# A change to a kernel

A Trainium2 kernel in raw Bass. Each change is traced through the code before it is run; then its result is given, and at the end why.

## The inputs

From the reference program:

~~~python
kernel_name = 'mk_cond_seq_d2_seqx_r4_7568c9'
~~~

The reference program's inputs, by name, type and shape:

~~~text
x: float32 [128, 64, 256]
cond_1024: float32 [128, 256]
L0_cond_mat_qkv_w: float32 [768, 256]
L0_cond_q_bias: float32 [256]
L0_cond_v_bias: float32 [256]
L0_cond_scale_mul: float32 [1, 16, 1, 1]
L0_cond_proj_w: float32 [256, 256]
L0_cond_proj_b: float32 [256]
L0_cond_ada_w: float32 [1536, 256]
L0_cond_ada_b: float32 [1536]
L0_cond_fc1_w: float32 [1024, 256]
L0_cond_fc1_b: float32 [1024]
L0_cond_fc2_w: float32 [256, 1024]
L0_cond_fc2_b: float32 [256]
L1_cond_norm_g: float32 [256]
L1_cond_norm_b: float32 [256]
L1_cond_Wq: float32 [256, 256]
L1_cond_bq: float32 [256]
L1_cond_Wk: float32 [256, 256]
L1_cond_bk: float32 [256]
L1_cond_Wv: float32 [256, 256]
L1_cond_bv: float32 [256]
L1_cond_emb_W: float32 [256, 512]
L1_cond_emb_b: float32 [512]
L1_cond_sn_g: float32 [256]
L1_cond_sn_b: float32 [256]
L1_cond_out_W: float32 [256, 256]
L1_cond_out_b: float32 [256]
~~~

## The kernel

This version passes the check below. Parts that the changes do not touch are left out, as marked.

~~~python
import math
from contextlib import ExitStack
import numpy as np
import concourse.bass as bass
from concourse import mybir
ALU = mybir.AluOpType
ACT = mybir.ActivationFunctionType
F32 = mybir.dt.float32
BF16 = mybir.dt.bfloat16
X_AXIS = mybir.AxisListType.X
P = 128
B, L, C = 128, 64, 256
H = 16
HD = C // H
D_FF = 1024
NC_ = C // P
SEQ = P // L
TILES = B // SEQ
UNROLL = 4
GROUPS = TILES // UNROLL
HPC = P // HD
G_ = HPC // 2
HI, LO = 0, 1
X_PARTS = (0, 1, 4, GROUPS)
LOG_100 = math.log(100.0)
LN2 = math.log(2.0)
class Tile:
    def __init__(self, j, u, unroll=UNROLL):
        self.j, self.u = j + u // unroll, u % unroll
        self.n = self.j * unroll + self.u
    def slot(self, slots):
        return self.u % slots
    def since(self, slots, each=1):
        if isinstance(self.n, int) and self.n < slots:
            return None
        return (self.n + 1 - slots) * each
    def rows(self, x):
        return x[:, bass.ds(self.j, 1), self.u]
def pipeline(eng, stages, tiles=TILES, unroll=UNROLL, reach=4):
    deepest = max(lag for lag, _ in stages)
    ahead = min(lag for lag, _ in stages)
    first = -(-(deepest + reach) // unroll)
    last = tiles // unroll + ahead // unroll
    def step(j, u, known):
        for lag, stage in stages:
            if known and not 0 <= unroll * j + u - lag < tiles:
                continue
            stage(Tile(j, u - lag, unroll))
    for s in range(unroll * (ahead // unroll), unroll * first):
        step(0, s, True)
    with eng.Fori(first, last) as j:
        for u in range(unroll):
            step(j, u, False)
    for s in range(unroll * last, tiles + deepest):
        step(0, s, True)
def condition_kernel(nc, x, cond, qkv_w, q_bias, v_bias, scale_mul, proj_w, proj_b, ada_w, ada_b,
                     fc1_w, fc1_b, fc2_w, fc2_b, norm_g, norm_b, wq, bq, wk, bk, wv, bv,
                     emb_w, emb_b, sn_g, sn_b, out_w, out_b, out):
    with ExitStack() as ctx:
        m = Shared(nc, ctx)
        setup(nc, m, x, cond, qkv_w, q_bias, v_bias, scale_mul, proj_w, proj_b, ada_w, ada_b,
              fc1_w, fc1_b, fc2_w, fc2_b, norm_g, norm_b, wq, bq, wk, bk, wv, bv,
              emb_w, emb_b, sn_g, sn_b, out_w, out_b)
        attention_pass(nc, m, x)
        feed_forward_pass(nc, m, fc2_w)
        linear_pass(nc, m, cond, out)
class Shared:
    def __init__(self, nc, ctx):
        def sb(name, shape, dt):
            return ctx.enter_context(nc.sbuf_tensor(name, shape, dt))
        self.x_all = sb("x_all", [P, GROUPS, UNROLL, C], F32)
        self.ident = sb("ident", [P, P], F32)
        self.minus_half = sb("minus_half", [P, UNROLL], F32)
        self.eps_norm3 = sb("eps_norm3", [P, 1], F32)
        self.eps_ln = sb("eps_ln", [P, 1], F32)
        self.scale1, self.shift1, self.scale2, self.shift2, self.scale3, self.shift3 = (
            sb(n, [P, NC_, B], F32) for n in ("scale1", "shift1", "scale2", "shift2", "scale3", "shift3"))
        self.gammas = nc.dram_tensor("gammas", [B, 2 * C], F32, kind="Internal").ap()
        self.w_qkv = sb("w_qkv", [P, NC_, 3 * C], F32)
        self.w_proj = sb("w_proj", [P, NC_, C], F32)
        self.w_fc1 = sb("w_fc1", [P, 2, NC_, D_FF], BF16)
        self.w_fc2 = sb("w_fc2", [P, 2, D_FF // P, C], BF16)
        self.w_qv3 = sb("w_qv3", [P, NC_, 2 * C], F32)
        self.w_k3 = sb("w_k3", [P, NC_, C], F32)
        self.w_out3 = sb("w_out3", [P, NC_, C], F32)
        self.fc1_full = sb("fc1_full", [P, NC_, D_FF], F32)
        self.x_here = [ctx.enter_context(nc.semaphore(f"x_here{i}")) for i in range(3)]
        self.ff_here = ctx.enter_context(nc.semaphore("ff_here"))
        self.linear_here = ctx.enter_context(nc.semaphore("linear_here"))
        self.b_qkv = sb("b_qkv", [P, 3 * C], F32)
        self.b_proj = sb("b_proj", [P, C], F32)
        self.b_fc2 = sb("b_fc2", [P, C], F32)
        self.b_qv3 = sb("b_qv3", [P, 2 * C], F32)
        self.b_out3 = sb("b_out3", [P, C], F32)
        self.b_fc1 = sb("b_fc1", [P, D_FF // P], F32)
        self.b_k3 = sb("b_k3", [P, NC_], F32)
        self.g_norm3 = sb("g_norm3", [P, NC_], F32)
        self.b_norm3 = sb("b_norm3", [P, NC_], F32)
        self.norm_weight = sb("norm_weight", [P, 2 * H], F32)
        self.log_256 = sb("log_256", [P, 1], F32)
        self.minus_shift = sb("minus_shift", [P, 1], F32)
        self.same_head = sb("same_head", [P, P], F32)
def setup(nc, m, x, cond, qkv_w, q_bias, v_bias, scale_mul, proj_w, proj_b, ada_w, ada_b,
          fc1_w, fc1_b, fc2_w, fc2_b, norm_g, norm_b, wq, bq, wk, bk, wv, bv,
          emb_w, emb_b, sn_g, sn_b, out_w, out_b):
    chunked = "(c p) n -> p c n"
    with ExitStack() as ctx:
        def sb(name, shape, dt=F32):
            return ctx.enter_context(nc.sbuf_tensor(name, shape, dt))
        def sem(name):
            return ctx.enter_context(nc.semaphore(name))
        cond_sb = sb("cond_sb", [P, C])
        cond_act = sb("cond_act", [P, C])
        cond_t = sb("cond_t", [P, NC_, B])
        w_ada = sb("w_ada", [P, NC_, 6 * C])
        w_emb = sb("w_emb", [P, NC_, 2 * C])
        b_ada_row = sb("b_ada_row", [P, 2 * C])
        b_ada = sb("b_ada", [P, 6 * NC_])
# ... lines 119 to 128 left out
        ps = [ctx.enter_context(nc.psum_tensor(f"set_ps{i}", [P, 512], F32)) for i in range(6)]
        cond_here = sem("cond_here")
        heads_here = sem("heads_here")
        ada_here = sem("ada_here")
        emb_here = sem("emb_here")
        attention_here = sem("attention_here")
        silu_done = sem("silu_done")
        exp_done = sem("exp_done")
# ... lines 137 to 144 left out
        gammas_stored = sem("gammas_stored")
        block = ctx.enter_context(nc.Block())
        def row(a):
            return a[None, :].to_broadcast([P, a.shape[0]])
        def column(a):
            return a.rearrange("(k p) -> p k", p=P)
        def load(eng, loads, signal):
            for to, source in loads:
                eng.dma_start(to, source, allow_slow_non_contiguous=True).then_inc(signal, 16)
        @block.sync
        def _(sp):
            load(sp, [(cond_sb[:], cond)], cond_here)
            load(sp, [(w_ada[:], ada_w.rearrange(chunked, p=P))], ada_here)
            load(sp, [(m.x_all[:, X_PARTS[0]:X_PARTS[1]], x_tiles(x)[:, X_PARTS[0]:X_PARTS[1]])], m.x_here[0])
            load(sp, [(m.w_qkv[:], qkv_w.rearrange(chunked, p=P))], attention_here)
            load(sp, [(w_emb[:], emb_w.rearrange(chunked, p=P))], emb_here)
            load(sp, [(m.w_proj[:], proj_w.rearrange(chunked, p=P))], attention_here)
            sp.wait_ge(gammas_made, 1)
            sp.dma_start(m.gammas, gamma_rows[:]).then_inc(gammas_stored, 16)
            sp.wait_ge(gammas_stored, 16)
            sp.wait_ge(attention_here, 16 * 5)
        @block.scalar
        def _(act):
            load(act, [(head_scale[:], scale_mul.rearrange("a h b c -> (a b c) h").to_broadcast([P, H]))], heads_here)
            load(act, [(b_ada_row[:], row(ada_b[0:2 * C])), (b_ada[:], column(ada_b))], ada_here)
            load(act, [(b_emb[:], column(emb_b)), (g_sn[:], column(sn_g)), (b_sn[:], column(sn_b))], emb_here)
            load(act, [(m.b_qkv[:, 0:C], row(q_bias)), (m.b_qkv[:, 2 * C:3 * C], row(v_bias)), (m.b_proj[:], row(proj_b))],
                 attention_here)
            act.wait_ge(cond_here, 16)
            act.activation(cond_act[:], cond_sb[:], ACT.Silu).then_inc(silu_done, 1)
            load(act, [(m.b_fc1[:], column(fc1_b)), (m.b_fc2[:], row(fc2_b))], m.ff_here)
            load(act, [(m.b_qv3[:, 0:C], row(bq)), (m.b_qv3[:, C:2 * C], row(bv)), (m.b_out3[:], row(out_b)),
                       (m.b_k3[:], column(bk)), (m.g_norm3[:], column(norm_g)), (m.b_norm3[:], column(norm_b))],
                 m.linear_here)
            act.wait_ge(heads_made, 1)
            act.activation(head_exp[:], head_scale[:], ACT.Exp).then_inc(exp_done, 1)
            act.wait_ge(consts_made, 8)
            act.activation(m.norm_weight[:, 0:H], head_scale[:], ACT.Exp, scale=-2.0)
            act.wait_ge(emb_here, 16 * 4)
            for i in (1, 2):
                part = slice(X_PARTS[i], X_PARTS[i + 1])
                load(act, [(m.x_all[:, part], x_tiles(x)[:, part])], m.x_here[i])
            load(act, [(m.fc1_full[:], fc1_w.rearrange(chunked, p=P))], m.ff_here)
            load(act, [(m.w_qv3[:, :, 0:C], wq.rearrange(chunked, p=P)), (m.w_qv3[:, :, C:2 * C], wv.rearrange(chunked, p=P)),
                      (m.w_k3[:], wk.rearrange(chunked, p=P)), (m.w_out3[:], out_w.rearrange(chunked, p=P))],
                 m.linear_here)
        @block.gpsimd
        def _(pool):
            pool.memset(m.ident[:], 0.0).then_inc(consts_made, 1)
            pool.memset(m.minus_half[:], -0.5).then_inc(consts_made, 1)
            pool.memset(m.b_qkv[:, C:2 * C], 0.0).then_inc(consts_made, 1)
            pool.memset(m.log_256[:], 8 * LN2).then_inc(consts_made, 1)
            pool.memset(m.norm_weight[:], 1.0).then_inc(consts_made, 1)
            pool.memset(m.eps_norm3[:], 1e-5).then_inc(consts_made, 1)
            pool.memset(m.eps_ln[:], 1e-6).then_inc(consts_made, 1)
            pool.memset(m.same_head[:], 1.0).then_inc(consts_made, 1)
            pool.wait_ge(consts_made, 8)
            pool.affine_select(out=m.ident[:], in_=m.ident[:], compare_op=ALU.not_equal, fill=1.0, base=0,
                               pattern=[[-1, P]], channel_multiplier=1).then_inc(consts_made, 1)
            pool.affine_select(out=band[:].rearrange("p (h e) -> p h e", e=HD),
                               in_=m.same_head[:].rearrange("p (h e) -> p h e", e=HD), compare_op=ALU.is_ge, fill=0.0,
                               base=0, pattern=[[-HD, HPC], [0, HD]], channel_multiplier=1).then_inc(consts_made, 1)
            pool.wait_ge(consts_made, 10)
            pool.affine_select(out=m.same_head[:].rearrange("p (h e) -> p h e", e=HD),
                               in_=band[:].rearrange("p (h e) -> p h e", e=HD), compare_op=ALU.is_ge, fill=0.0,
                               base=HD - 1, pattern=[[HD, HPC], [0, HD]], channel_multiplier=-1).then_inc(consts_made, 1)
            pool.wait_ge(consts_made, 11)
        @block.tensor
        def _(pe):
            pe.wait_ge(consts_made, 9)
            pe.wait_ge(silu_done, 1)
            for c in range(NC_):
                last = pe.transpose(ps[0][:, c * P:(c + 1) * P], cond_act[:, c * P:(c + 1) * P], m.ident[:])
            last.then_inc(transposed, 1)
            pe.wait_ge(cond_t_made, 1)
            pe.wait_ge(ada_here, 16 * 3)
            for c in range(NC_):
                last = pe.matmul(ps[1][:, :], cond_t[:, c, :], w_ada[:, c, 0:2 * C], start=(c == 0), stop=(c == NC_ - 1))
            last.then_inc(products, 1)
            for k in range(8):
                for c in range(NC_):
                    last = pe.matmul(ps[2 + k // 4][:, (k % 4) * B:(k % 4 + 1) * B],
                                     w_ada[:, c, 2 * C + k * P:2 * C + (k + 1) * P], cond_t[:, c, :],
                                     start=(c == 0), stop=(c == NC_ - 1))
            last.then_inc(products, 1)
            pe.wait_ge(emb_here, 16 * 4)
            for k in range(4):
                for c in range(NC_):
                    last = pe.matmul(ps[4][:, k * B:(k + 1) * B], w_emb[:, c, k * P:(k + 1) * P], cond_t[:, c, :],
                                     start=(c == 0), stop=(c == NC_ - 1))
            last.then_inc(products, 1)
        @block.vector
        def _(dve):
            dve.wait_ge(heads_here, 16)
            dve.tensor_scalar(head_scale[:], head_scale[:], LOG_100, None, ALU.min).then_inc(heads_made, 1)
            dve.wait_ge(heads_made, 1)
            dve.wait_ge(exp_done, 1)
            dve.tensor_reduce(top[:], head_exp[:], X_AXIS, ALU.max).then_inc(heads_made, 1)
            dve.wait_ge(heads_made, 2)
            dve.tensor_scalar(top[:], top[:], -80.0, 0.0, ALU.add, ALU.max).then_inc(heads_made, 1)
            dve.wait_ge(heads_made, 3)
            dve.tensor_scalar(m.minus_shift[:], top[:], -1.0, None, ALU.mult)
            dve.wait_ge(transposed, 1)
            dve.tensor_copy(cond_t[:], ps[0][:, 0:NC_ * B].rearrange("p (c b) -> p c b", c=NC_)).then_inc(cond_t_made, 1)
            dve.wait_ge(ada_here, 16 * 3)
            dve.wait_ge(products, 1)
            dve.tensor_tensor(gamma_rows[:], ps[1][:], b_ada_row[:], ALU.add).then_inc(gammas_made, 1)
            dve.wait_ge(products, 2)
            for k, (to, one) in enumerate(((m.scale1, 1.0), (m.scale2, 1.0), (m.shift1, 0.0), (m.shift2, 0.0))):
                for c in range(NC_):
                    i = k * NC_ + c
                    dve.tensor_scalar(to[:, c, :], ps[2 + i // 4][:, (i % 4) * B:(i % 4 + 1) * B],
                                      b_ada[:, 2 * NC_ + i:2 * NC_ + i + 1], one, ALU.add, ALU.add)
            dve.wait_ge(emb_here, 16 * 4)
            dve.tensor_scalar(b_sn_half[:], b_sn[:], 0.5, None, ALU.mult).then_inc(b_halved, 1)
            dve.wait_ge(products, 3)
            for c in range(NC_):
                dve.tensor_scalar(scale_plus[:, c, :], ps[4][:, c * B:(c + 1) * B], b_emb[:, c:c + 1], 1.0,
                                  ALU.add, ALU.add).then_inc(modulations, 1)
                dve.tensor_scalar(m.shift3[:, c, :], ps[4][:, (NC_ + c) * B:(NC_ + c + 1) * B],
                                  b_emb[:, NC_ + c:NC_ + c + 1], 0.5, ALU.add, ALU.mult).then_inc(modulations, 1)
            dve.wait_ge(modulations, 4)
            dve.wait_ge(b_halved, 1)
            for c in range(NC_):
                dve.tensor_scalar(m.scale3[:, c, :], scale_plus[:, c, :], g_sn[:, c:c + 1], 0.5, ALU.mult, ALU.mult)
                dve.scalar_tensor_tensor(m.shift3[:, c, :], scale_plus[:, c, :], b_sn_half[:, c:c + 1], m.shift3[:, c, :],
                                         ALU.mult, ALU.add)
def x_tiles(x):
    return x.rearrange("(j u s) l c -> (s l) j u c", s=SEQ, u=UNROLL)
def reuse(eng, sem, tile, slots, each=1):
    count = tile.since(slots, each)
    if count is not None:
        eng.wait_ge(sem, count)
def bank_free(eng, sem, tile, offset, each=1):
    n = tile.n + offset
    if isinstance(n, int):
        if n < 0:
            return
        n = min(n, TILES - 1)
    eng.wait_ge(sem, (n + 1) * each)
def attention_pass(nc, m, x):
    PAIRS = H // 2
    VW = HD + 1
    with ExitStack() as ctx:
        def sb(name, shape, dt=F32, slots=2):
            return [ctx.enter_context(nc.sbuf_tensor(f"{name}{i}", shape, dt)) for i in range(slots)]
        def sem(name):
            return ctx.enter_context(nc.semaphore(name))
        stats = sb("stats", [P, 6])
        mean_var = sb("mean_var", [P, 2], F32, 4)
        rstd = sb("rstd", [P, 1], F32, 4)
        x_hat = sb("x_hat", [P, C])
        x1_t = sb("x1_t", [P, NC_, P])
        qk = sb("qk", [P, 2 * C], F32, 4)
        v_full = sb("v_full", [P, C], F32, 4)
        v_split = sb("v_split", [P, 2, PAIRS, 2, HD], BF16)
# ... lines 301 to 315 left out
        ps_x = ctx.enter_context(nc.psum_tensor("ps_x", [P, 512], F32))
        ps_qk = ctx.enter_context(nc.psum_tensor("ps_qk", [P, 512], F32))
        ps_v = ctx.enter_context(nc.psum_tensor("ps_v", [P, 512], F32))
        ps_qkt = ctx.enter_context(nc.psum_tensor("ps_qkt", [P, 512], F32))
        ps_s = ctx.enter_context(nc.psum_tensor("ps_s", [P, SEQ, PAIRS, L], F32))
        ps_o = ctx.enter_context(nc.psum_tensor("ps_o", [P, SEQ, 512], F32))
# ... lines 322 to 367 left out
        block = ctx.enter_context(nc.Block())
        gamma1 = m.gammas.rearrange("(j u s) n -> s j u n", s=SEQ, u=UNROLL)
        @block.sync
        def _(sp):
            def load_gain(t):
                if isinstance(t.n, int):
                    reuse(sp, branch_gained, t, 4)
                for s in range(SEQ):
                    source = gamma1[s:s + 1, bass.ds(t.j, 1), t.u, 0:C]
                    sp.dma_start(gain[t.slot(4)][s * L:(s + 1) * L, :],
                                 source.rearrange("s j n -> (s j) n").to_broadcast([L, C])
                                 ).then_inc(gain_here[t.slot(4)], 16)
            def place_k(t):
                if t.since(2) is None:
                    sp.wait_ge(k_cleared, 2)
                sp.wait_ge(qk_lo_made, t.n + 1)
                a = t.slot(2)
                for g in range(G_):
                    for r in range(2):
                        rows = slice((2 * g + r) * HD, (2 * g + r + 1) * HD)
                        sp.dma_start(
                            k_pairs[a][rows, :, :, :, g, r, :].rearrange("p a c s k -> p (a c s) k"),
                            qk_t[a][rows, 1].rearrange("p a c (s k) -> p (a c s) k", s=SEQ)
                        ).then_inc(k_pairs_here[a], 16)
            pipeline(sp, [(4, place_k), (8, load_gain)])
            sp.wait_ge(x_updated, TILES)
            sp.wait_ge(m.ff_here, 16 * 3)
        @block.gpsimd
        def _(pool):
            for a in range(4):
                pool.memset(v_pairs[a][:], 0.0).then_inc(cleared, 1)
            pool.wait_ge(cleared, 4)
            for a in range(4):
                for r in range(2):
                    pool.memset(v_pairs[a][r * L:(r + 1) * L, :, HI, r, :, HD:VW], 1.0).then_inc(ones_set, 1)
            pool.wait_ge(ones_set, 8)
            def rstd_of(t):
                a = t.slot(2)
                reuse(pool, x_hat_made, t, 4)
                pool.wait_ge(mean_made, t.n + 1)
                pool.tensor_tensor(rstd[t.slot(4)][:], mean_var[t.slot(4)][:, 1:2], m.eps_ln[:], ALU.add).then_inc(var_eps_made, 1)
                pool.wait_ge(var_eps_made, t.n + 1)
                pool.tensor_tensor(rstd[t.slot(4)][:], rstd[t.slot(4)][:], m.minus_half[:, 0:1], ALU.pow).then_inc(rstd_made, 1)
            def normalise(t):
                a = t.slot(2)
                pool.wait_ge(factors_made, t.n + 1)
                reuse(pool, qk_turned, t, 2)
                pool.tensor_tensor(heads(qk_hat[a][:]), heads(qk[t.slot(4)][:]), over_channels(factors[a][:]), ALU.mult
                                   ).then_inc(qk_hat_made, 1)
            def update(t):
                a = t.slot(2)
                pool.wait_ge(branch_made, t.n + 1)
                pool.wait_ge(gain_here[t.slot(4)], (t.j + 1) * 16 * SEQ)
                pool.tensor_tensor(branch[a][:], branch[a][:], gain[t.slot(4)][:], ALU.mult).then_inc(branch_gained, 1)
            def add(t):
                a = t.slot(2)
                pool.wait_ge(branch_gained, t.n + 1)
                pool.tensor_tensor(t.rows(m.x_all), t.rows(m.x_all), branch[a][:, None, :], ALU.add
                                   ).then_inc(x_updated, 1)
            def split_fc1(t):
                if isinstance(t.n, int) and t.n == TILES - 1:
                    pool.wait_ge(fc1_hi_made, 1)
                    pool.tensor_tensor(m.w_fc1[:, LO], m.fc1_full[:], m.w_fc1[:, HI], ALU.subtract)
            def e_lo(t):
                a = t.slot(2)
                pool.wait_ge(exp_made, t.n + 1)
                reuse(pool, pv_done, t, 2)
                pool.tensor_tensor(flat(e_split[a][:, LO]), flat(e_full[a][:]), flat(e_split[a][:, HI]), ALU.subtract
                                   ).then_inc(e_lo_made, 1)
            pipeline(pool, [(4, normalise), (1, rstd_of), (10, update), (10, add), (6, e_lo), (7, split_fc1)])
        @block.scalar
        def _(act):
            def modulate_second(t):
                a = t.slot(2)
                act.wait_ge(x1_made, t.n + 1)
                reuse(act, qkv_done, t, 2)
                for s in range(SEQ):
                    act.activation(x1_t[a][:, 1, s * L:(s + 1) * L], ps_xt[:, P + s * L:P + (s + 1) * L], ACT.Identity,
                                   bias=by_seq(m.shift1, 1, t, s), scale=by_seq(m.scale1, 1, t, s)
                                   ).then_inc(x1_second, 1)
            def square(t):
                a = t.slot(2)
                act.wait_ge(qk_biased, t.n + 1)
                reuse(act, norms_made, t, 2)
                act.activation(squares[a][:], qk[t.slot(4)][:], ACT.Square).then_inc(squared, 1)
            def v_hi(t):
                a = t.slot(2)
                act.wait_ge(v_biased, t.n + 1)
                reuse(act, v_placed, t, 2)
                act.activation(v_split[a][:, HI].rearrange("p k r e -> p (k r e)"), v_full[t.slot(4)][:], ACT.Copy
                               ).then_inc(v_hi_made, 1)
            def logs(t):
                a = t.slot(2)
                act.wait_ge(norms_weighted, t.n + 1)
                reuse(act, factors_made, t, 2)
                act.activation(log_norms[a][:], norms[a][:], ACT.Ln, scale=65536.0).then_inc(logs_made, 1)
            def factor(t):
                a = t.slot(2)
                act.wait_ge(logs_made, t.n + 1)
                reuse(act, qk_hat_made, t, 2)
                act.activation(factors[a][:], log_norms[a][:], ACT.Exp, bias=m.log_256[:], scale=-0.5).then_inc(factors_made, 1)
            def qk_hi(t):
                a = t.slot(2)
                act.wait_ge(qk_turned, t.n + 1)
                reuse(act, scores_done, t, 2)
                act.activation(qk_t[a][:, :, HI].rearrange("p w c k -> p w (c k)"),
                               ps_qkt[:, :].rearrange("p (w k) -> p w k", w=2), ACT.Copy).then_inc(qk_hi_made, 1)
            def split_fc1(t):
                if isinstance(t.n, int) and t.n == TILES - 1:
                    act.wait_ge(m.ff_here, 16 * 3)
                    act.activation(m.w_fc1[:, HI], m.fc1_full[:], ACT.Copy).then_inc(fc1_hi_made, 1)
            def high_exponentials(t):
                a = t.slot(2)
                act.wait_ge(scores_done, t.n + 1)
                reuse(act, pv_done, t, 2)
                act.activation(flat(e_split[a][:, HI]), flat(ps_s[:]), ACT.Exp, bias=m.minus_shift[:])
            def full_exponentials(t):
                a = t.slot(2)
                reuse(act, e_lo_made, t, 2)
                act.activation(flat(e_full[a][:]), flat(ps_s[:]), ACT.Exp, bias=m.minus_shift[:]).then_inc(exp_made, 1)
            def o_copy(t):
                a = t.slot(2)
                act.wait_ge(o_turned, t.n + 1)
                reuse(act, proj_done, t, 2)
                act.activation(o_t[a][:].rearrange("p c k -> p (c k)"), ps_ot, ACT.Copy).then_inc(o_t_made, 1)
            act.preload_act_table_set("natural_log_exp_and_others")
            pipeline(act, [(3, square), (6, high_exponentials), (2, modulate_second), (4, split_fc1), (4, qk_hi),
                           (6, full_exponentials), (3, logs), (3, factor), (4, v_hi), (8, o_copy)])
        @block.tensor
        def _(pe):
# ... lines 498 to 548 left out
            def qkv(t):
# ... lines 550 to 558 left out
                for c in range(NC_):
                    last = pe.matmul(ps_vv, x1_t[a][:, c, :], m.w_qkv[:, c, 2 * C:3 * C], start=(c == 0), stop=(c == NC_ - 1))
                last.then_inc(qkv_done, 1)
            def turn_x(t):
# ... lines 563 to 568 left out
                last.then_inc(x_hat_t, 1)
            pipeline(pe, [(6, scores), (4, turn_qk), (9, project), (7, probs_v), (8, turn_o), (2, qkv), (1, turn_x)])
        @block.vector
        def _(dve):
# ... lines 573 to 580 left out
            def modulate(t):
# ... lines 582 to 584 left out
                for s in range(SEQ):
                    at = slice(s * L, (s + 1) * L)
                    last = dve.tensor_scalar(x1_t[a][:, 0, at], ps_xt[:, at], by_seq(m.scale1, 0, t, s),
                                             by_seq(m.shift1, 0, t, s), ALU.mult, ALU.add)
                last.then_inc(x1_made, 1)
            def residual(t):
                a = t.slot(2)
                dve.wait_ge(proj_done, t.n + 1)
                reuse(dve, x_updated, t, 2)
                dve.tensor_tensor(branch[a][:], ps_y, m.b_proj[:], ALU.add).then_inc(branch_made, 1)
# ... lines 595 to 601 left out
            def place_v(t):
                a = t.slot(2)
                dve.wait_ge(v_lo_made, t.n + 1)
                reuse(dve, pv_done, t, 4)
                if isinstance(t.n, int) and t.n < 4:
                    dve.wait_ge(cleared, 4)
                for s in range(SEQ):
# ... lines 609 to 612 left out
            def outputs(t):
                a = t.slot(2)
                dve.wait_ge(pv_done, t.n + 1)
                dve.reciprocal(inv_sum[a][:], o_blocks[:, :, :, 0, :, HD]).then_inc(sums_inverted, 1)
                dve.wait_ge(sums_inverted, t.n + 1)
                reuse(dve, o_turned, t, 2)
                for g in range(2):
                    for s in range(SEQ):
                        to = o_full[a][s * L:(s + 1) * L, :].rearrange("p (k g r e) -> p k g r e", g=2, r=2, e=HD)[:, :, g]
                        last = dve.tensor_tensor(
                            to, o_blocks[g * L:(g + 1) * L, s, :, g, :, 0:HD],
                            inv_sum[a][g * L:(g + 1) * L, s, :, :, None].to_broadcast([L, PAIRS // 2, 2, HD]), ALU.mult)
                last.then_inc(o_made, 1)
            def statistics(t):
                a = t.slot(2)
                if isinstance(t.n, int) and t.n in (0, UNROLL, 2 * UNROLL):
                    dve.wait_ge(m.x_here[t.n // UNROLL], 16)
                if not isinstance(t.n, int) or t.n:
                    dve.wait_ge(stats_made, t.n)
                reuse(dve, mean_made, t, 2)
                reuse(dve, x_hat_made, t, 4)
                dve.bn_stats(stats[a][:], t.rows(m.x_all).rearrange("p j n -> p (j n)")).then_inc(stats_made, 1)
            def aggregate(t):
                a = t.slot(2)
                if t.n is TILES - 1:
                    dve.wait_ge(stats_made, TILES)
                    dve.wait_ge(x_hat_made, TILES - 4)
                dve.bn_aggr(mean_var[t.slot(4)][:], stats[a][:]).then_inc(mean_made, 1)
            def qk_lo(t):
# ... lines 642 to 646 left out
            def hat(t):
                a = t.slot(2)
                dve.wait_ge(rstd_made, t.n + 1)
                reuse(dve, x_hat_t, t, 2)
                dve.tensor_scalar(x_hat[a][:, None, :], t.rows(m.x_all), mean_var[t.slot(4)][:, 0:1], rstd[t.slot(4)][:],
                                  ALU.subtract, ALU.mult).then_inc(x_hat_made, 1)
            def biases(t):
# ... lines 654 to 660 left out
            for a in range(2):
                dve.memset(k_pairs[a][:], 0.0).then_inc(k_cleared, 1)
            pipeline(dve, [(3, biases), (2, modulate), (8, outputs), (5, place_v), (3, reduce_norms), (4, qk_lo),
                           (1, hat), (9, residual), (-1, statistics), (0, aggregate), (4, v_low)])
def half(t, each):
    return ((t.j * UNROLL + t.u) // 2 + 1) * each if isinstance(t.j, int) else (t.j * (UNROLL // 2) + t.u // 2 + 1) * each
def heads(a):
    return a.rearrange("p (h e) -> p h e", e=HD)
def over_channels(a):
    return a[:, :, None].to_broadcast([a.shape[0], a.shape[1], HD])
def flat(a):
    names = " ".join("abcdef"[:len(a.shape) - 1])
    return a.rearrange(f"p {names} -> p ({names})")
def by_seq(a, c, t, s):
    return a[:, c, :].rearrange("p (j k) -> p j k", k=UNROLL * SEQ)[:, bass.ds(t.j, 1), t.u * SEQ + s]
def feed_forward_pass(nc, m, fc2_w):
    T = UNROLL
    BLOCKS = TILES // T
    SPLITS = ((HI, HI), (HI, LO), (LO, HI))
    F_CHUNKS = D_FF // P
    N = T * P
    with ExitStack() as ctx:
        def sb(name, shape, dt=F32, slots=2):
            return [ctx.enter_context(nc.sbuf_tensor(f"f_{name}{i}", shape, dt)) for i in range(slots)]
        def sem(name):
            return ctx.enter_context(nc.semaphore(f"f_{name}"))
        fc2_full = sb("fc2_full", [P, F_CHUNKS, C], F32, 1)[0]
        stats = sb("stats", [P, T, 6])
        mean_var = sb("mean_var", [P, T, 2])
# ... lines 690 to 697 left out
        ps_t = ctx.enter_context(nc.psum_tensor("f_ps_t", [P, NC_, N], F32))
        ps_h = [ctx.enter_context(nc.psum_tensor(f"f_ps_h{i}", [P, N], F32)) for i in range(4)]
        ps_y = ctx.enter_context(nc.psum_tensor("f_ps_y", [P, T, C], F32))
        gain_here = [sem(f"gain_here{i}") for i in range(2)]
        fc2_here = sem("fc2_here")
        w_hi_made = sem("w_hi_made")
        w_lo_made = sem("w_lo_made")
# ... lines 705 to 721 left out
        x_updated = sem("x_updated")
        block = ctx.enter_context(nc.Block())
        gamma2 = m.gammas.rearrange("(b u s) n -> s b u n", s=SEQ, u=T)
        def rows(t):
            return m.x_all[:, bass.ds(t.n, 1)].rearrange("p b u n -> p (b u) n")
        def by_block(a, t):
            a = a[:].rearrange("p c (b s) -> p c b s", s=T * SEQ)[:, :, bass.ds(t.n, 1), :]
            return a.rearrange("p c b s -> p c (b s)")[:, :, :, None].to_broadcast([P, NC_, T * SEQ, L])
        def run(eng, stages):
            pipeline(eng, stages, BLOCKS, 2, 2)
        @block.sync
        def _(sp):
            sp.dma_start(fc2_full[:], fc2_w.rearrange("(c p) n -> p c n", p=P)).then_inc(fc2_here, 16)
            sp.wait_ge(m.linear_here, 16 * 10)
        @block.gpsimd
        def _(pool):
            def shift(t):
                pool.wait_ge(x_scaled, t.n + 1)
                pool.tensor_tensor(x2[:].rearrange("p c (s l) -> p c s l", l=L),
                                   x2[:].rearrange("p c (s l) -> p c s l", l=L), by_block(m.shift2, t), ALU.add
                                   ).then_inc(x2_made, 1)
            def rstd_of(t):
                a = t.slot(2)
                reuse(pool, x_hat_made, t, 2, T)
                pool.wait_ge(mean_made, (t.n + 1) * T)
                pool.tensor_tensor(rstd[a][:], mean_var[a][:, :, 1], m.eps_ln[:].to_broadcast([P, T]), ALU.add
                                   ).then_inc(var_eps_made, 1)
                pool.wait_ge(var_eps_made, t.n + 1)
                pool.tensor_tensor(rstd[a][:], rstd[a][:], m.minus_half[:], ALU.pow).then_inc(rstd_made, 1)
            def update(t):
                a = t.slot(2)
                pool.wait_ge(branch_made, t.n + 1)
                pool.wait_ge(gain_here[a], (t.j + 1) * 16 * SEQ)
                pool.tensor_tensor(branch[a][:], branch[a][:], gain[a][:], ALU.mult).then_inc(branch_gained, 1)
            def add(t):
                a = t.slot(2)
                pool.wait_ge(branch_gained, t.n + 1)
                pool.tensor_tensor(rows(t), rows(t), branch[a][:], ALU.add).then_inc(x_updated, 1)
            def split_fc2(t):
                if isinstance(t.n, int) and t.n == 0:
                    pool.wait_ge(w_hi_made, 1)
                    pool.tensor_tensor(m.w_fc2[:, LO], fc2_full[:], m.w_fc2[:, HI], ALU.subtract).then_inc(w_lo_made, 1)
            def h_low_odd(t):
                a = t.slot(2)
                for f in range(1, F_CHUNKS, 2):
                    pool.wait_ge(h_made, t.n * F_CHUNKS + f + 1)
                    pool.tensor_tensor(h_split[a][:, LO, f], h[f % 4][:], h_split[a][:, HI, f], ALU.subtract
                                       ).then_inc(h_lo_odd, 1)
            run(pool, [(2, shift), (2, split_fc2), (0, rstd_of), (5, update), (5, add), (3, h_low_odd)])
        @block.scalar
        def _(act):
            def load_gain(t):
                a = t.slot(2)
                reuse(act, branch_gained, t, 2)
                for s in range(SEQ):
                    source = gamma2[s:s + 1, bass.ds(t.n, 1), :, C:2 * C].rearrange("s b u n -> (s b) u n")
                    act.dma_start(gain[a][s * L:(s + 1) * L], source.to_broadcast([L, T, C])
                                  ).then_inc(gain_here[a], 16)
            def split_fc2(t):
                if isinstance(t.n, int) and t.n == 0:
                    act.wait_ge(fc2_here, 16)
                    act.activation(m.w_fc2[:, HI], fc2_full[:], ACT.Copy).then_inc(w_hi_made, 1)
            def x2_high(t):
                a = t.slot(2)
                act.wait_ge(x2_made, t.n + 1)
                reuse(act, fc1_done, t, 2, F_CHUNKS)
                act.activation(x2_split[a][:, HI], x2[:], ACT.Copy).then_inc(x2_hi_made, 1)
            def gelus(t):
                a = t.slot(2)
                reuse(act, fc2_done, t, 2, 2)
                for f in range(F_CHUNKS):
                    act.wait_ge(fc1_done, t.n * F_CHUNKS + f + 1)
                    if f >= 4 or not isinstance(t.n, int) or t.n > 0:
                        half_way = t.n * (F_CHUNKS // 2) + f // 2 - 1
                        act.wait_ge(h_lo_odd if f % 2 else h_lo_even, half_way)
                    act.activation(h_split[a][:, HI, f], ps_h[f % 4][:], ACT.Gelu, bias=m.b_fc1[:, f:f + 1])
                    act.activation(h[f % 4][:], ps_h[f % 4][:], ACT.Gelu, bias=m.b_fc1[:, f:f + 1]).then_inc(h_made, 1)
            run(act, [(0, split_fc2), (4, load_gain), (2, x2_high), (3, gelus)])
        @block.tensor
        def _(pe):
            def fc2(t, tiles):
                a = t.slot(2)
                pe.wait_ge(h_lo_even, (t.n + 1) * (F_CHUNKS // 2))
                pe.wait_ge(h_lo_odd, (t.n + 1) * (F_CHUNKS // 2))
                if isinstance(t.n, int) and t.n == 0:
                    pe.wait_ge(w_lo_made, 1)
                reuse(pe, branch_made, t, 1)
                for i in tiles:
                    for f in range(F_CHUNKS):
                        for k, (hs, ws) in enumerate(SPLITS):
                            last = pe.matmul(ps_y[:, i], h_split[a][:, hs, f, i * P:(i + 1) * P], m.w_fc2[:, ws, f],
                                             start=(f == 0 and k == 0), stop=(f == F_CHUNKS - 1 and k == 2))
                last.then_inc(fc2_done, 1)
            def fc2_first(t):
                fc2(t, range(T // 2))
            def fc2_second(t):
                fc2(t, range(T // 2, T))
            def turn_x(t):
                a = t.slot(2)
                pe.wait_ge(x_hat_made, (t.n + 1) * T)
                reuse(pe, x_scaled, t, 1)
                for i in range(T):
                    for c in range(NC_):
                        last = pe.transpose(ps_t[:, c, i * P:(i + 1) * P], x_hat[a][:, i, c * P:(c + 1) * P], m.ident[:])
                last.then_inc(x_turned, 1)
            def fc1(t, chunks):
                a = t.slot(2)
                pe.wait_ge(x2_lo_made, t.n + 1)
                for f in chunks:
                    if f >= 4 or not isinstance(t.n, int) or t.n > 0:
                        pe.wait_ge(h_made, t.n * F_CHUNKS + f - 3)
                    for k, (ws, xs) in enumerate(SPLITS):
                        for c in range(NC_):
                            last = pe.matmul(ps_h[f % 4][:], m.w_fc1[:, ws, c, f * P:(f + 1) * P], x2_split[a][:, xs, c],
                                             start=(k == 0 and c == 0), stop=(k == 2 and c == NC_ - 1))
                    last.then_inc(fc1_done, 1)
            def fc1_first(t):
                fc1(t, range(F_CHUNKS // 2))
            def fc1_second(t):
                fc1(t, range(F_CHUNKS // 2, F_CHUNKS))
            run(pe, [(3, fc1_first), (4, fc2_first), (3, fc1_second), (1, turn_x), (4, fc2_second)])
        @block.vector
        def _(dve):
            def scale(t):
                dve.wait_ge(x_turned, t.n + 1)
                reuse(dve, x2_hi_made, t, 1)
                reuse(dve, x2_lo_made, t, 1)
                dve.tensor_tensor(x2[:].rearrange("p c (s l) -> p c s l", l=L),
                                  ps_t[:].rearrange("p c (s l) -> p c s l", l=L), by_block(m.scale2, t), ALU.mult
                                  ).then_inc(x_scaled, 1)
            def hat(t):
                a = t.slot(2)
                dve.wait_ge(rstd_made, t.n + 1)
                reuse(dve, x_turned, t, 2)
                for i in range(T):
                    dve.tensor_scalar(x_hat[a][:, i], rows(t)[:, i], mean_var[a][:, i, 0:1], rstd[a][:, i:i + 1],
                                      ALU.subtract, ALU.mult).then_inc(x_hat_made, 1)
            def statistics(t):
                a = t.slot(2)
                if not isinstance(t.n, int) or t.n:
                    dve.wait_ge(stats_made, t.n * T)
                reuse(dve, x_hat_made, t, 2, T)
                for i in range(T):
                    dve.bn_stats(stats[a][:, i], rows(t)[:, i]).then_inc(stats_made, 1)
            def aggregate(t):
                a = t.slot(2)
                if t.n is BLOCKS - 1:
                    dve.wait_ge(stats_made, BLOCKS * T)
                    dve.wait_ge(x_hat_made, (BLOCKS - 2) * T)
                for i in range(T):
                    dve.bn_aggr(mean_var[a][:, i], stats[a][:, i]).then_inc(mean_made, 1)
            def x2_low(t):
                a = t.slot(2)
                dve.wait_ge(x2_hi_made, t.n + 1)
                reuse(dve, fc1_done, t, 2, F_CHUNKS)
                dve.tensor_tensor(x2_split[a][:, LO], x2[:], x2_split[a][:, HI], ALU.subtract).then_inc(x2_lo_made, 1)
            def residual(t):
                a = t.slot(2)
                dve.wait_ge(fc2_done, (t.n + 1) * 2)
                reuse(dve, x_updated, t, 2)
                dve.tensor_tensor(branch[a][:], ps_y[:], m.b_fc2[:, None, :].to_broadcast([P, T, C]), ALU.add
                                  ).then_inc(branch_made, 1)
            def h_low_even(t):
                a = t.slot(2)
                reuse(dve, fc2_done, t, 2, 2)
                for f in range(0, F_CHUNKS, 2):
                    dve.wait_ge(h_made, t.n * F_CHUNKS + f + 1)
                    dve.tensor_tensor(h_split[a][:, LO, f], h[f % 4][:], h_split[a][:, HI, f], ALU.subtract
                                      ).then_inc(h_lo_even, 1)
            run(dve, [(2, scale), (1, hat), (-1, statistics), (0, aggregate), (2, x2_low), (3, h_low_even),
                      (4, residual)])
def linear_pass(nc, m, cond, out):
    SPLITS = ((HI, HI), (HI, LO), (LO, HI))
    Y_LAG = 8
    NK = NC_ * SEQ
    with ExitStack() as ctx:
        def sb(name, shape, dt=F32, slots=2):
            return [ctx.enter_context(nc.sbuf_tensor(f"l_{name}{i}", shape, dt)) for i in range(slots)]
        def ps(name, shape):
            return ctx.enter_context(nc.psum_tensor(f"l_{name}", shape, F32))
        def sem(name):
            return ctx.enter_context(nc.semaphore(f"l_{name}"))
# ... lines 904 to 980 left out
        def k_of(a):
            return a[:, 0:C].rearrange("p (k l) -> p k l", l=L)
        def q_of(a):
            return a[:, C:2 * C].rearrange("p (h e) -> p h e", e=HD)
        def by_token(a):
            return a[:, :, None].to_broadcast([P, NK, L])
        def by_seq_over_tokens(a, t):
            a = a[:].rearrange("p c (j u s) -> p c j u s", u=UNROLL, s=SEQ)[:, :, bass.ds(t.j, 1), t.u, :]
            return a.rearrange("p c j s -> p c (j s)")[:, :, :, None].to_broadcast([P, NC_, SEQ, L])
        def tokens_by_seq(a):
            return a.rearrange("p c (s l) -> p c s l", l=L)
        @block.sync
        def _(sp):
            sp.wait_ge(stored, 16 * GROUPS)
        @block.gpsimd
        def _(pool):
            def update(t):
                a = t.slot(2)
                pool.wait_ge(branch_made, t.n + 1)
                pool.wait_ge(gate_here[t.slot(4)], (t.j + 1) * 16 * SEQ)
                pool.tensor_tensor(branch[a][:], branch[a][:], gate[t.slot(4)][:], ALU.mult).then_inc(branch_gained, 1)
            def add(t):
                a = t.slot(2)
                pool.wait_ge(branch_gained, t.n + 1)
                pool.tensor_tensor(t.rows(m.x_all), t.rows(m.x_all), branch[a][:, None, :], ALU.add
                                   ).then_inc(x_updated, 1)
            def kv_low(t):
                a = t.slot(2)
                pool.wait_ge(kv_hi_made, t.n + 1)
                reuse(pool, y_done, t, 2)
                pool.tensor_tensor(kv_split[a][:, LO], kv[a][:], kv_split[a][:, HI], ALU.subtract
                                   ).then_inc(kv_lo_made, 1)
            def softmax(t):
                a = t.slot(2)
                pool.wait_ge(sums_inverted, t.n + 1)
                pool.tensor_tensor(k_of(kq[t.slot(4)]), k_of(kq[t.slot(4)]), by_token(sums[t.slot(4)][:, 0:NK]), ALU.mult
                                   ).then_inc(softmax_made, 1)
                pool.tensor_tensor(q_of(kq[t.slot(4)]), q_of(kq[t.slot(4)]), over_channels(sums[t.slot(4)][:, NK:]), ALU.mult
                                   ).then_inc(softmax_made, 1)
            def lower(t):
                a = t.slot(2)
                pool.wait_ge(tops_made, t.n + 1)
                pool.tensor_tensor(q_of(kq[t.slot(4)]), q_of(kq[t.slot(4)]), over_channels(q_tops[a][:]), ALU.subtract
                                   ).then_inc(q_lowered, 1)
            def v_low(t):
                pool.wait_ge(v_hi_made, t.n + 1)
                reuse(pool, kv_done, t, 4)
                pool.tensor_tensor(v_split[t.slot(4)][:, LO], v_full[t.slot(4)][:], v_split[t.slot(4)][:, HI],
                                   ALU.subtract).then_inc(v_lo_made, 1)
            def inverse_deviations(t):
                a = t.slot(2)
                first = isinstance(t.n, int) and t.n < Y_LAG
                pool.wait_ge(mean_made, t.n + 1)
                reuse(pool, x_hat_made, t, 2)
                if not first:
                    pool.wait_ge(y_mean_made, t.n + 1 - Y_LAG)
                power(a, slice(0, 1 if first else 2), t.n + 1)
            def last_inverse_deviations(t):
                if isinstance(t.n, int) and t.n + Y_LAG >= TILES:
                    pool.wait_ge(y_mean_made, t.n + 1)
                    power((t.n + Y_LAG) % 2, slice(1, 2), t.n + Y_LAG + 1)
            def power(a, which, nth):
                width = which.stop - which.start
                pool.tensor_tensor(rstd[a][:, which], mean_var[a][:, which, 1], m.eps_norm3[:].to_broadcast([P, width]),
                                   ALU.add).then_inc(var_eps_made, 1)
                pool.wait_ge(var_eps_made, nth)
                pool.tensor_tensor(rstd[a][:, which], rstd[a][:, which], m.minus_half[:, 0:width], ALU.pow
                                   ).then_inc(rstd_made, 1)
            pipeline(pool, [(5, softmax), (0, inverse_deviations), (Y_LAG, last_inverse_deviations), (4, lower),
                            (7, kv_low), (12, update), (5, v_low), (12, add)])
        @block.scalar
        def _(act):
# ... lines 1053 to 1058 left out
            def store(t):
                if t.u == UNROLL - 1:
                    act.wait_ge(x_updated, t.n + 1)
                    act.dma_start(x_tiles(out)[:, bass.ds(t.j, 1)], m.x_all[:, bass.ds(t.j, 1)]).then_inc(stored, 16)
            def modulate(t):
                a = t.slot(2)
# ... lines 1065 to 1071 left out
            def tanhs(t):
                a = t.slot(2)
                act.wait_ge(z_made, (t.n + 1) * NK)
                act.activation(tanh[a][:], z_t[a][:], ACT.Tanh).then_inc(tanh_made, 1)
# ... lines 1076 to 1085 left out
            def q_exponentials(t):
                act.wait_ge(q_lowered, t.n + 1)
                act.activation(kq[t.slot(4)][:, C:2 * C], kq[t.slot(4)][:, C:2 * C], ACT.Exp).then_inc(q_exp_made, 1)
# ... lines 1089 to 1185 left out
        def _(dve):
# ... lines 1187 to 1197 left out
            def y_statistics(t):
                a = t.slot(2)
                dve.wait_ge(y_done, t.n + 1)
                reuse(dve, y_hat_made, t, 2)
                dve.bn_stats(y_stats[a][:], ps_y[:]).then_inc(y_stats_made, 1)
# ... lines 1203 to 1220 left out
            def kq_low(t):
                a = t.slot(2)
                dve.wait_ge(kq_hi_made, t.n + 1)
                dve.tensor_tensor(kq_t[t.slot(4)][:, LO], ps_kq[:], kq_t[t.slot(4)][:, HI], ALU.subtract).then_inc(kq_lo_made, 1)
# ... lines 1225 to 1246 left out
            def k_top_bias(t):
                a = t.slot(2)
                dve.wait_ge(k_top_found, t.n + 1)
                dve.tensor_tensor(k_tops[a][:], k_tops[a][:], k_bias, ALU.add).then_inc(k_top_biased, 1)
# ... lines 1251 to 1260 left out
            def statistics(t):
                a = t.slot(2)
                if not isinstance(t.n, int) or t.n:
                    dve.wait_ge(stats_made, t.n)
                reuse(dve, x_hat_made, t, 2)
                dve.bn_stats(stats[a][:], t.rows(m.x_all).rearrange("p j n -> p (j n)")).then_inc(stats_made, 1)
            def aggregate(t):
                a = t.slot(2)
# ... lines 1269 to 1282 left out
_INS = ["x", "cond_1024", "L0_cond_mat_qkv_w", "L0_cond_q_bias", "L0_cond_v_bias", "L0_cond_scale_mul",
# ... lines 1284 to 1287 left out
_TURNED = {"L0_cond_mat_qkv_w", "L0_cond_proj_w", "L0_cond_ada_w", "L0_cond_fc1_w", "L0_cond_fc2_w"}
def kernel(**inputs):
# ... lines 1290 to 1293 left out
    for name in _INS:
# ... lines 1295 to 1297 left out
        args.append(nc.dram_tensor(f"in_{name}", a.shape, mybir.dt.from_np(a.dtype), kind="ExternalInput").ap())
    args.append(nc.dram_tensor("out_0", (B, L, C), F32, kind="ExternalOutput").ap())
# ... lines 1300 to 1303 left out
~~~

## The check

Each version is built for the chip and then run in the instruction-level simulator with its race detector on. The run must end, and the outputs must be finite and agree with the reference within bounds. A version can fail by a data race, a semaphore race, a deadlock, NaN or inf, wrong values, a read of memory that it has not written, or a refusal by the build. The simulator fills memory that was never written with NaN and refuses most reads of bytes that still belong to an earlier tile. The race detector takes semaphore waits and drains, with what follows from them, as order. Queue order serves between TensorE's matmuls and transposes, except in the row-tile case below; on another engine it does not order a compute instruction's write after an earlier compute instruction's read, whatever the distance. It also counts as data races, when nothing orders them, two engines on one PSUM bank and 32-partition quadrant, reads included; two matmuls from different row tiles of one tiling mode into one bank and quadrant; and two Pool instructions in which different Q7 cores both read or both write the same 16 partitions, the cores being counted from each operand's start partition. A wait on an engine's compute instruction covers its earlier compute instructions. Most reads of SBUF or PSUM bytes last written under another tensor's name are refused, padding included.

## Change 1, to the kernel above

~~~diff
--- before.py
+++ after.py
@@ -21,6 +21,7 @@
 HPC = P // HD
 G_ = HPC // 2
 HI, LO = 0, 1
+CHUNKED = "(c p) n -> p c n"
 X_PARTS = (0, 1, 4, GROUPS)
 LOG_100 = math.log(100.0)
 LN2 = math.log(2.0)
@@ -61,8 +62,8 @@
         setup(nc, m, x, cond, qkv_w, q_bias, v_bias, scale_mul, proj_w, proj_b, ada_w, ada_b,
               fc1_w, fc1_b, fc2_w, fc2_b, norm_g, norm_b, wq, bq, wk, bk, wv, bv,
               emb_w, emb_b, sn_g, sn_b, out_w, out_b)
-        attention_pass(nc, m, x)
-        feed_forward_pass(nc, m, fc2_w)
+        attention_pass(nc, m, x, fc1_w)
+        feed_forward_pass(nc, m, fc2_w, wq, wk, wv, out_w)
         linear_pass(nc, m, cond, out)
 class Shared:
     def __init__(self, nc, ctx):
@@ -103,7 +104,6 @@
 def setup(nc, m, x, cond, qkv_w, q_bias, v_bias, scale_mul, proj_w, proj_b, ada_w, ada_b,
           fc1_w, fc1_b, fc2_w, fc2_b, norm_g, norm_b, wq, bq, wk, bk, wv, bv,
           emb_w, emb_b, sn_g, sn_b, out_w, out_b):
-    chunked = "(c p) n -> p c n"
     with ExitStack() as ctx:
         def sb(name, shape, dt=F32):
             return ctx.enter_context(nc.sbuf_tensor(name, shape, dt))
@@ -154,14 +154,16 @@
         @block.sync
         def _(sp):
             load(sp, [(cond_sb[:], cond)], cond_here)
-            load(sp, [(w_ada[:], ada_w.rearrange(chunked, p=P))], ada_here)
+            load(sp, [(w_ada[:], ada_w.rearrange(CHUNKED, p=P))], ada_here)
             load(sp, [(m.x_all[:, X_PARTS[0]:X_PARTS[1]], x_tiles(x)[:, X_PARTS[0]:X_PARTS[1]])], m.x_here[0])
-            load(sp, [(m.w_qkv[:], qkv_w.rearrange(chunked, p=P))], attention_here)
-            load(sp, [(w_emb[:], emb_w.rearrange(chunked, p=P))], emb_here)
-            load(sp, [(m.w_proj[:], proj_w.rearrange(chunked, p=P))], attention_here)
+            load(sp, [(m.w_qkv[:], qkv_w.rearrange(CHUNKED, p=P))], attention_here)
+            load(sp, [(w_emb[:], emb_w.rearrange(CHUNKED, p=P))], emb_here)
+            load(sp, [(m.w_proj[:], proj_w.rearrange(CHUNKED, p=P))], attention_here)
             sp.wait_ge(gammas_made, 1)
             sp.dma_start(m.gammas, gamma_rows[:]).then_inc(gammas_stored, 16)
             sp.wait_ge(gammas_stored, 16)
+            part = slice(X_PARTS[1], X_PARTS[2])
+            load(sp, [(m.x_all[:, part], x_tiles(x)[:, part])], m.x_here[1])
             sp.wait_ge(attention_here, 16 * 5)
         @block.scalar
         def _(act):
@@ -180,14 +182,6 @@
             act.activation(head_exp[:], head_scale[:], ACT.Exp).then_inc(exp_done, 1)
             act.wait_ge(consts_made, 8)
             act.activation(m.norm_weight[:, 0:H], head_scale[:], ACT.Exp, scale=-2.0)
-            act.wait_ge(emb_here, 16 * 4)
-            for i in (1, 2):
-                part = slice(X_PARTS[i], X_PARTS[i + 1])
-                load(act, [(m.x_all[:, part], x_tiles(x)[:, part])], m.x_here[i])
-            load(act, [(m.fc1_full[:], fc1_w.rearrange(chunked, p=P))], m.ff_here)
-            load(act, [(m.w_qv3[:, :, 0:C], wq.rearrange(chunked, p=P)), (m.w_qv3[:, :, C:2 * C], wv.rearrange(chunked, p=P)),
-                      (m.w_k3[:], wk.rearrange(chunked, p=P)), (m.w_out3[:], out_w.rearrange(chunked, p=P))],
-                 m.linear_here)
         @block.gpsimd
         def _(pool):
             pool.memset(m.ident[:], 0.0).then_inc(consts_made, 1)
@@ -282,9 +276,10 @@
             return
         n = min(n, TILES - 1)
     eng.wait_ge(sem, (n + 1) * each)
-def attention_pass(nc, m, x):
+def attention_pass(nc, m, x, fc1_w):
     PAIRS = H // 2
     VW = HD + 1
+    FIRST_OF_PART = [UNROLL * g for g in X_PARTS[:3]]
     with ExitStack() as ctx:
         def sb(name, shape, dt=F32, slots=2):
             return [ctx.enter_context(nc.sbuf_tensor(f"{name}{i}", shape, dt)) for i in range(slots)]
@@ -377,6 +372,12 @@
                     sp.dma_start(gain[t.slot(4)][s * L:(s + 1) * L, :],
                                  source.rearrange("s j n -> (s j) n").to_broadcast([L, C])
                                  ).then_inc(gain_here[t.slot(4)], 16)
+            def load_later(t):
+                if isinstance(t.n, int) and t.n < GROUPS - X_PARTS[2]:
+                    group = slice(X_PARTS[2] + t.n, X_PARTS[2] + t.n + 1)
+                    sp.dma_start(m.x_all[:, group], x_tiles(x)[:, group]).then_inc(m.x_here[2], 16)
+                if isinstance(t.n, int) and t.n == GROUPS - X_PARTS[2] - 1:
+                    sp.dma_start(m.fc1_full[:], fc1_w.rearrange(CHUNKED, p=P)).then_inc(m.ff_here, 16)
             def place_k(t):
                 if t.since(2) is None:
                     sp.wait_ge(k_cleared, 2)
@@ -389,7 +390,7 @@
                             k_pairs[a][rows, :, :, :, g, r, :].rearrange("p a c s k -> p (a c s) k"),
                             qk_t[a][rows, 1].rearrange("p a c (s k) -> p (a c s) k", s=SEQ)
                         ).then_inc(k_pairs_here[a], 16)
-            pipeline(sp, [(4, place_k), (8, load_gain)])
+            pipeline(sp, [(4, place_k), (0, load_later), (8, load_gain)])
             sp.wait_ge(x_updated, TILES)
             sp.wait_ge(m.ff_here, 16 * 3)
         @block.gpsimd
@@ -625,8 +626,9 @@
                 last.then_inc(o_made, 1)
             def statistics(t):
                 a = t.slot(2)
-                if isinstance(t.n, int) and t.n in (0, UNROLL, 2 * UNROLL):
-                    dve.wait_ge(m.x_here[t.n // UNROLL], 16)
+                if isinstance(t.n, int) and t.n in FIRST_OF_PART:
+                    part = FIRST_OF_PART.index(t.n)
+                    dve.wait_ge(m.x_here[part], 16 * (GROUPS - X_PARTS[2] if part == 2 else 1))
                 if not isinstance(t.n, int) or t.n:
                     dve.wait_ge(stats_made, t.n)
                 reuse(dve, mean_made, t, 2)
@@ -673,7 +675,7 @@
     return a.rearrange(f"p {names} -> p ({names})")
 def by_seq(a, c, t, s):
     return a[:, c, :].rearrange("p (j k) -> p j k", k=UNROLL * SEQ)[:, bass.ds(t.j, 1), t.u * SEQ + s]
-def feed_forward_pass(nc, m, fc2_w):
+def feed_forward_pass(nc, m, fc2_w, wq, wk, wv, out_w):
     T = UNROLL
     BLOCKS = TILES // T
     SPLITS = ((HI, HI), (HI, LO), (LO, HI))
@@ -731,7 +733,9 @@
             pipeline(eng, stages, BLOCKS, 2, 2)
         @block.sync
         def _(sp):
-            sp.dma_start(fc2_full[:], fc2_w.rearrange("(c p) n -> p c n", p=P)).then_inc(fc2_here, 16)
+            sp.dma_start(fc2_full[:], fc2_w.rearrange(CHUNKED, p=P)).then_inc(fc2_here, 16)
+            for to, source in ((m.w_qv3[:, :, 0:C], wq), (m.w_qv3[:, :, C:2 * C], wv), (m.w_k3[:], wk), (m.w_out3[:], out_w)):
+                sp.dma_start(to, source.rearrange(CHUNKED, p=P)).then_inc(m.linear_here, 16)
             sp.wait_ge(m.linear_here, 16 * 10)
         @block.gpsimd
         def _(pool):
~~~

### Trace

1. Hunks in order.
   - Module constant `CHUNKED` replaces the local `chunked`.
   - `attention_pass` gains `fc1_w`; `feed_forward_pass` gains `wq, wk, wv, out_w`.
   - Setup, sync queue: spelling changes, and after `gammas_stored` a load of `m.x_all[:, 1:4]` on `m.x_here[1]`.
   - Setup, scalar queue: removes `act.wait_ge(emb_here, 16 * 4)`, both later x loads, the `fc1_full` load and the four linear weight loads.
   - Attention: `FIRST_OF_PART`; a new sync stage `load_later` at lag 0 (twelve x groups on `x_here[2]`, `fc1_full` on `ff_here`).
   - `statistics` waits at other tiles and counts.
   - Feed-forward sync: four weight loads on `m.linear_here`.

2. Constants. `SEQ` = 2, `TILES` = 64, `GROUPS` = 16, `X_PARTS` = (0, 1, 4, 16), `FIRST_OF_PART` = [0, 4, 16]. `chunked` has no remaining use in a printed line, and the left-out setup lines sit among tensor and semaphore declarations. They cannot be checked further.

3. The removed `act.wait_ge(emb_here, 16 * 4)`. Did it protect an access? After it the scalar queue only issued loads into `Shared` tensors. The readers of `w_emb`, `b_emb`, `g_sn` and `b_sn` are TensorE and VectorE, and both keep `wait_ge(emb_here, 16 * 4)`. Those waits also prove that the DMAs into setup scratch have landed before the scope ends. The removed wait only delayed traffic.

4. The load of part 1 on sync. It comes after the gamma store has landed. Destination `x_all[:, 1:4]` is shared memory, with no other writer in setup. `attention_here` still totals 5 × 16: two loads from sync and three from scalar. `x_here[1]` gets one DMA, hence 16, and `statistics` waits 16 at tile 4, the first tile of group 1. Tiles 4 to 15 are exactly groups 1 to 3.

5. The sync pipeline shape changes, because the minimum lag falls from 4 to 0. Deepest is 8, so `first` = ceil(12/4) = 3. `last` was 16 + 1 = 17 and is now 16 + 0 = 16. The prologue was s = 4..11 and is now 0..11; the loop was s = 12..67 and is now 12..63; the epilogue was 68..71 and is now 64..71. `place_k` covers 0..7, 8..59 and 60..63: all 64 tiles once. `load_gain` covers 0..3, 4..55 and 56..63: all 64 once. At s = 0..3 the known-range test drops both.

6. `load_later` at lag 0. In the prologue n = s = 0..11, all integers, and `t.n < 12` holds for all, so groups 4..15 are each loaded once. At n = 11 `fc1_full` is loaded too. In the loop `t.n` is symbolic and nothing is issued; in the epilogue n ≥ 64 is filtered. `x_here[2]` reaches 12 × 16 = 192.

7. Does the wait on `x_here[2]` ever get emitted? It requires tile 16 to be an integer on VectorE. There the deepest lag is 9 and the smallest -1, so `first` = ceil(13/4) = 4, the prologue runs s = -4..15, and `statistics` handles n = s + 1, up to 16. At s = 15 n is the integer 16, `index` gives 2, and the wait is `16 * 12` = 192. The first symbolic tile is 17. A margin of exactly one tile, and it holds.

8. Can an intermediate count satisfy a wait while a group is missing? The Trainium skill warns that two DMAs in flight on one semaphore fill each other's count. Here the only printed wait is for the complete total, 192, so every engine share of all twelve must have landed. The same goes for `ff_here`: two bias loads plus `fc1_full` make 48, waited at `16 * 3` by scalar and sync.

9. Can sync be held so that group 15 never issues? At s = 11 sync first runs `place_k(7)`, waiting `qk_lo_made` ≥ 8; earlier steps need less. VectorE runs `qk_lo(7)` at its step 11, whereas the 192 wait sits at step 15. Nothing at steps up to 11 reads groups 4 and up: those steps reach tile 12 at most, in group 3. `load_gain` for n ≤ 3 has no reuse wait. No cycle arises from this.

10. The epilogue's four newly static gain steps. At s = 64, `load_gain(56)` now waits `branch_gained` ≥ 53, meaning Pool's `update(52)`. That is Pool step 62, and needs `residual(52)` at VectorE step 61. The gain for 52 was issued at s = 60. Key placement for tile 61 comes later at s = 65, but the step-61 work needs scores only up to about tile 55. No hang follows.

11. Loop gain writes have no `branch_gained` wait. Is their order still covered? At step s `place_k(s-4)` precedes `load_gain(s-8)` in the list and waits for `qk_lo(s-4)`. On VectorE that follows `residual(s-10)` in the step before, whose printed `reuse(dve, x_updated, t, 2)` needs the add of tile s-12. That add waited for `update(s-12)`, the previous reader of the slot. The same chain covers s = 12..63, and the new stage sits between them without breaking it.

12. Memory conflicts during attention. The new DMAs write groups 4..15 while Pool adds into tiles already past statistics, in lower groups. Pool's first add to tile 16 follows `statistics(16)` through the dependency chain, so also the 192. `hat(16)` is later VectorE work after the same wait. `fc1_full` is read first by scalar `split_fc1` at tile 63 after 48, and by Pool after `fc1_hi_made`. No race found.

13. Feed-forward loads. `linear_here` has six loads from setup on scalar and four here: 160, and sync waits `16 * 10` before its block body ends, ahead of the linear pass. Destinations `w_qv3`, `w_k3` and `w_out3` are shared tensors that no printed feed-forward line touches.

14. Legality of the plain `dma_start` calls without `allow_slow_non_contiguous`. `x_tiles(x)[:, group]` is [128, 1, 4, 256] with a contiguous last dimension; `w_qv3[:, :, 0:C]` has 256 contiguous elements; inputs are whole DRAM tensors, so `n` is contiguous. Partition is dim 0 throughout. No SBUF is added.

15. No fault was found. The riskiest new access is the late load of group 15, closed by `dve.wait_ge(m.x_here[part], ...)` with 192 at the static tile 16. Left-out lines might hold another wait on `x_here`, which leaves a small doubt. The forecast is a pass.

Verdict before the run: it passes the check (chance of passing: 93 in 100).

### Result

The version passed the check.

## Why change 1 passed

A near version deadlocked:

~~~text
DeadlockException: Deadlock detected!
simulate(): machine quiescent with 42 timeline(s) still parked — deadlock:
  core 0 I-1366: parked on SemWait { wait: SyncWait { sync_type: semaphore, id: 103, ant_name: Some("ff_here"), wait_mode: sem_ge_imm, wait_value: Some(48), wait_reg: None }, receive_overhead_ns: 8 }
  core 0 I-3377: parked on SemWait { wait: SyncWait { sync_type: semaphore, id: 156, ant_name: Some("exp_made"), wait_mode: sem_ge_imm, wait_value: Some(62), wait_reg: None }, receive_overhead_ns: 29 }
~~~

From that version to this one:

~~~diff
--- before.py
+++ after.py
@@ -377,5 +377,5 @@
                     group = slice(X_PARTS[2] + t.n, X_PARTS[2] + t.n + 1)
                     sp.dma_start(m.x_all[:, group], x_tiles(x)[:, group]).then_inc(m.x_here[2], 16)
-                elif isinstance(t.n, int) and t.n == GROUPS - X_PARTS[2]:
+                if isinstance(t.n, int) and t.n == GROUPS - X_PARTS[2] - 1:
                     sp.dma_start(m.fc1_full[:], fc1_w.rearrange(CHUNKED, p=P)).then_inc(m.ff_here, 16)
             def place_k(t):
~~~

The easiest place to break was `load_later`, whose branches issue nothing unless `isinstance(t.n, int)`. On sync the lags are 4, 0 and 8, so `first` is ceil((8 + 4) / 4) = 3. The static prologue runs s = 0..11; tile 12 is the first symbolic one. The line `t.n == GROUPS - X_PARTS[2] - 1` selects 11, the last static tile, so `fc1_full` is loaded and `ff_here` reaches 48: two bias loads and this one.

The near version used `elif` with `t.n == GROUPS - X_PARTS[2]`, which is 12. That tile belongs to the Fori loop, where `t.n` is not an int, so the load was never emitted and `ff_here` stopped at 32. I-1366 is parked on `ff_here` ≥ 48; this is likely `act.wait_ge(m.ff_here, 16 * 3)` in scalar `split_fc1` at tile 63, step 67. The later stage of that step, `full_exponentials(61)`, would raise `exp_made` to 62. I-3377 waits for exactly that value. Pool's `e_lo(61)` is one such wait; the left-out TensorE lines may hold another, and the message does not name the engine.

With `if` replacing `elif`, tile 11 takes both branches: it loads group 15 as well as `fc1_full`. The deciding rule comes from the code: where `t.n` is not an int in the Fori loop, a stage guarded by an int test acts only in steps unrolled outside Fori. The message confirms its effect.

On a chip. No chip run of this version is shown, and a pass in the simulator leaves that open.

The trace in hindsight. The forecast was right. Step 6 decided it: the static tiles are 0..11, and "at n = 11 `fc1_full` is loaded too"; step 8 then counts 48 on `ff_here`. Step 15 ranked the load of group 15 as the riskiest access, whereas the near run broke the neighbouring `fc1_full` load, which step 6 had closed. The pass settles, for the simulator, the doubt in step 15 about another wait on `x_here`, and the hang doubts of steps 9 and 10. Steps 2 and 15 rested in part on left-out lines.

To carry over. When a one-off load is placed in a software-pipelined stage behind an int test, compute `first` from that engine's own lags and check that the selected tile falls in a statically unrolled step; then recount the semaphore total its waiters expect.
